# A change to a kernel

A Trainium2 kernel in raw Bass. Each change is traced through the code before it is run; then its result is given, and at the end why.

## The inputs

The reference program's inputs, by name, type and shape:

~~~text
x: float32 [2, 1024, 256]
ctx_512: float32 [2, 64, 128]
g_xattn: float32 [2]
g_ffn: float32 [2]
L0_xattn_ln1_g: float32 [256]
L0_xattn_ln1_b: float32 [256]
L0_xattn_ln2_g: float32 [256]
L0_xattn_ln2_b: float32 [256]
L0_xattn_a1_wq: float32 [16, 256, 32]
L0_xattn_a1_wk: float32 [16, 256, 32]
L0_xattn_a1_wv: float32 [16, 256, 32]
L0_xattn_a1_li1_w: float32 [512, 256]
L0_xattn_a1_li1_b: float32 [256]
L0_xattn_a1_lnx_g: float32 [256]
L0_xattn_a1_lnx_b: float32 [256]
L0_xattn_a1_lny_g: float32 [256]
L0_xattn_a1_lny_b: float32 [256]
L0_xattn_a1_ln3_g: float32 [256]
L0_xattn_a1_ln3_b: float32 [256]
L0_xattn_a1_li2_w: float32 [256, 1024]
L0_xattn_a1_li2_b: float32 [1024]
L0_xattn_a1_li3_w: float32 [1024, 256]
L0_xattn_a1_li3_b: float32 [256]
L0_xattn_a2_wq: float32 [16, 256, 32]
L0_xattn_a2_wk: float32 [16, 128, 32]
L0_xattn_a2_wv: float32 [16, 128, 32]
L0_xattn_a2_li1_w: float32 [512, 256]
L0_xattn_a2_li1_b: float32 [256]
L0_xattn_a2_lnx_g: float32 [256]
L0_xattn_a2_lnx_b: float32 [256]
L0_xattn_a2_lny_g: float32 [128]
L0_xattn_a2_lny_b: float32 [128]
L0_xattn_a2_ln3_g: float32 [256]
L0_xattn_a2_ln3_b: float32 [256]
L0_xattn_a2_li2_w: float32 [256, 1024]
L0_xattn_a2_li2_b: float32 [1024]
L0_xattn_a2_li3_w: float32 [1024, 256]
L0_xattn_a2_li3_b: float32 [256]
L0_ffn_wqkv: float32 [2, 256, 1536]
L0_ffn_q_scale: float32 [2, 64]
L0_ffn_k_scale: float32 [2, 64]
L0_ffn_wo: float32 [2, 512, 256]
L0_ffn_ln_g: float32 [2, 256]
L0_ffn_ln_b: float32 [2, 256]
L0_ffn_w1: float32 [2, 256, 1364]
L0_ffn_b1: float32 [2, 1364]
L0_ffn_w2: float32 [2, 682, 256]
L0_ffn_b2: float32 [2, 256]
L1_xattn_Wq: float32 [256, 256]
L1_xattn_bq: float32 [256]
L1_xattn_Wk: float32 [128, 256]
L1_xattn_bk: float32 [256]
L1_xattn_Wv: float32 [128, 256]
L1_xattn_bv: float32 [256]
L1_xattn_Wo: float32 [256, 256]
L1_xattn_bo: float32 [256]
L1_ffn_norm_weight: float32 [256]
L1_ffn_router_weight: float32 [16, 256]
L1_ffn_router_bias: float32 [16]
L1_ffn_fc1_weight: float32 [16, 1024, 256]
L1_ffn_fc1_bias: float32 [16, 1024]
L1_ffn_fc2_weight: float32 [16, 256, 1024]
L1_ffn_fc2_bias: float32 [16, 256]
~~~

## The kernel

This version passes the check below. Parts that the changes do not touch are left out, as marked.

~~~python
def build(nc, io, out):
    import concourse.bass as bass
    from concourse import mybir
    from collections import namedtuple
    from contextlib import ExitStack
    F32, F16, BF16, U32, I32 = mybir.dt.float32, mybir.dt.float16, mybir.dt.bfloat16, mybir.dt.uint32, mybir.dt.int32
    ALU = mybir.AluOpType
    ACT = mybir.ActivationFunctionType
    X = mybir.AxisListType.X
    P = 128
    B, N, D = io["x"].shape
    TOK = B * N
    NT = TOK // P
    TPB = N // P
    J = 4
    G = NT // J
    GW = J * P
    KD = D // P
    EPS = 1e-5
    def signals(phase, names, last=True):
        sems = []
        for n in names.split():
            sems.append(nc.alloc_semaphore(f"{phase}_{n.lstrip('@')}"))
            if not n.startswith("@"):
                nc.gpsimd.sem_inc(sems[-1], 1)
        if last:
            nc.all_engine_barrier()
        return namedtuple("Signals", names.replace("@", ""))(*sems)
# ... lines 29 to 31 left out
    def sb(name, shape, dt=F32, where=None):
        return (where or stack).enter_context(nc.sbuf_tensor(name, shape, dt))
    def ps(name, shape, where, dt=F32):
        return where.enter_context(nc.psum_tensor(name, shape, dt))
# ... lines 36 to 39 left out
    with stack:
# ... lines 41 to 45 left out
        gate = sb("gate", [P, 4])
        H1, _, D1 = io["L0_xattn_a1_wq"].shape
        HD = H1 * D1
        MC = HD // P
# ... lines 50 to 58 left out
        def tail_weights(c):
# ... lines 60 to 70 left out
            def ahead(sp, sem, name, width, norm):
                count = dealt_rows(sp, sem, w1, io[name + "li1_w"], width)
                sp.dma_start(w2[:], io[name + "li2_w"].rearrange("(k p) n -> p k n", p=P)).then_inc(sem, 16)
                sp.dma_start(w3[:], io[name + "li3_w"].rearrange("(k p) n -> p k n", p=P)).then_inc(sem, 16)
                sp.dma_start(b1[:], rows(io[name + "li1_b"])).then_inc(sem, 16)
                sp.dma_start(b3[:], rows(io[name + "li3_b"])).then_inc(sem, 16)
                if norm:
                    sp.dma_start(ng[:], rows(io["L0_xattn_ln2_g"])).then_inc(sem, 16)
                    sp.dma_start(nb[:], rows(io["L0_xattn_ln2_b"])).then_inc(sem, 16)
                with nc.allow_non_contiguous_dma(reason="small vectors by channel"):
                    sp.dma_start(b2[:], chan(io[name + "li2_b"])).then_inc(sem, 16)
                    sp.dma_start(aff[:, 0, :], chan(io[name + "ln3_g"])).then_inc(sem, 16)
                    sp.dma_start(aff[:, 1, :], chan(io[name + "ln3_b"])).then_inc(sem, 16)
                return count + (144 if norm else 112)
# ... lines 85 to 87 left out
        CT, CD = io["ctx_512"].shape[1:]
        def cross_weights(phase, W, x_affine, y_affine, wq_ap, wk_ap, wv_ap, biases, c):
# ... lines 90 to 98 left out
            def ahead(sp, sem):
                sp.dma_start(y[:], io["ctx_512"].rearrange("b t c -> (b t) c")).then_inc(sem, 16)
                sp.dma_start(wk[:], wk_ap).then_inc(sem, 16)
                sp.dma_start(wv[:], wv_ap).then_inc(sem, 16)
                sp.dma_start(wq[:], wq_ap.rearrange("(k p) n -> p k n", p=P)).then_inc(sem, 16)
                with nc.allow_non_contiguous_dma(reason="small vectors by channel"):
                    if x_affine:
                        sp.dma_start(aff[:, 0, :], chan(x_affine[0])).then_inc(sem, 16)
                        sp.dma_start(aff[:, 1, :], chan(x_affine[1])).then_inc(sem, 16)
                        sp.dma_start(yaff[:, 0:1], chan(y_affine[0])).then_inc(sem, 16)
                        sp.dma_start(yaff[:, 1:2], chan(y_affine[1])).then_inc(sem, 16)
                    if biases:
                        sp.dma_start(bq[:], chan(biases[0])).then_inc(sem, 16)
                        sp.dma_start(bk[:], chan(biases[1])).then_inc(sem, 16)
                if biases:
                    sp.dma_start(bv[:], rows(biases[2])).then_inc(sem, 16)
                return 64 + (64 if x_affine else 0) + (48 if biases else 0)
# ... lines 116 to 134 left out
        with ExitStack() as c:
# ... lines 136 to 154 left out
            zps = [ps(f"zps{k}", [P, GW], c) for k in range(KD)]
# ... lines 156 to 161 left out
            with nc.Block() as block:
# ... lines 163 to 194 left out
                def _(pool):
# ... lines 196 to 200 left out
                    pool.affine_select(out=ident[:], in_=ident[:], compare_op=ALU.not_equal, fill=1.0,
                                       base=0, pattern=[[-1, P]], channel_multiplier=1).then_inc(s.ident_done, 1)
# ... lines 203 to 299 left out
                def _(act):
# ... lines 301 to 310 left out
                    def affine(g):
# ... lines 312 to 314 left out
                        for k in range(KD):
                            act.activation(xTs[g % 2][:, k, :], zps[k][:], ACT.Identity, bias=aff[:, 1, k:k + 1],
                                           scale=aff[:, 0, k:k + 1]).then_inc(s.affine_done, 1)
                        for k in range(KD):
                            act.activation(yTs[g % 2][:, k, :], zps[k][:], ACT.Identity, bias=aff[:, 3, k:k + 1],
                                           scale=aff[:, 2, k:k + 1]).then_inc(s.affine_done, 1)
                    def high_part(g, n):
# ... lines 322 to 325 left out
                        act.activation(parts[:, t, 0, m, :], pps[n % 6][:], ACT.Copy,
                                       scale=SCALE1 if t == 0 else 1.0).then_inc(s.hi_done, 1)
# ... lines 328 to 353 left out
                def _(pe):
# ... lines 355 to 364 left out
                    def project(g, n):
                        pe.wait_ge(s.affine_done, g * 4 + (2 if n < 4 else 4))
                        last = g * 12 + n - 6
                        if last >= 0:
                            if last % 12 < 8:
                                pe.wait_ge(s.lo_done, last // 12 * 8 + last % 12 + 1)
                            else:
                                pe.wait_ge(s.v_done, last // 12 * 4 + last % 12 - 7)
                        if g == 0 and n % 4 == 0:
                            pe.wait_ge((s.wq_in, s.wk_in, s.wv_in)[n // 4], 16)
                        for k in range(KD):
                            if n < 4:
                                mm = pe.matmul(pps[n % 6][:], wq[:, k, n * P:(n + 1) * P], xTs[g % 2][:, k, :],
                                               start=(k == 0), stop=(k == KD - 1))
                            elif n < 8:
                                mm = pe.matmul(pps[n % 6][:], wk[:, k, (n - 4) * P:(n - 3) * P], yTs[g % 2][:, k, :],
                                               start=(k == 0), stop=(k == KD - 1))
                            else:
                                mm = pe.matmul(pps[n % 6][:], yTs[g % 2][:, k, (n - 8) * P:(n - 7) * P], wv[:, k, :],
                                               start=(k == 0), stop=(k == KD - 1))
                        mm.then_inc(s.proj_done, 1)
# ... lines 386 to 392 left out
        with ExitStack() as c:
# ... lines 394 to 399 left out
            after = sb("after", [P, P], F32, c)
# ... lines 401 to 406 left out
            HB = N // 2
# ... lines 408 to 429 left out
            with nc.Block() as block:
# ... lines 431 to 518 left out
                def _(dve):
# ... lines 520 to 536 left out
                    def output(tile):
# ... lines 538 to 540 left out
                        dve.tensor_tensor(ores[:, quad, i * P:(i + 1) * P], wps[:, 1, :], rT[:],
                                          ALU.mult).then_inc(s.out_done, 1)
# ... lines 543 to 586 left out
                def _(pool):
                    pool.memset(after[:], 0.0).then_inc(s.cleared, 1)
                    pool.wait_ge(s.cleared, 1)
                    pool.affine_select(out=after[:], in_=after[:], compare_op=ALU.is_ge, fill=1.0,
                                       base=0, pattern=[[1, P]], channel_multiplier=-1).then_inc(s.after_ready, 1)
# ... lines 592 to 603 left out
                        pool.tensor_tensor(blk, blk, after[:], ALU.mult).then_inc(s.masked, 1)
            release(s)
# ... lines 606 to 612 stand in the diff
            NW = HQ * CT
            NP2 = H // 2
            WIDE = 2 * DK
            NC = P // WIDE
# ... lines 617 to 625 stand in the diff
                nmax = sb(phase + "nmax", [P, 2, H], F32, c)
                NPB = 4
                prob = sb(phase + "prob", [P, NPB, H * CT], F32, c)
                pT = sb(phase + "pT", [P, 2, H * CT], F32, c)
                total = sb(phase + "total", [P, 2, H], F32, c)
                rinv = sb(phase + "rinv", [P, 2, H], F32, c)
                sps = [ps(f"{phase}s{i}", [P, H * CT], c) for i in range(2)]
                zps = ps(phase + "z_ps", [P, KD * P], c)
# ... lines 634 to 640 stand in the diff
                QPAIR = sum(1 for n in range(LEAD_Q + 1) if n % J < MC)
                def z_bank(t):
                    return ops[:, 0:KD * P] if t % 2 and t < ZPAIR else zps[:]
                def q_bank(n):
                    return tps[:] if chunk(n) % 2 and chunk(n) < QPAIR else qps[:]
                def live(t):
                    return 0 <= t < NT
                def chunk(n):
                    return n // J * MC + n % J
                def asked(n):
                    return live(n) and n % J < MC
                START = -LEAD_X - 1
                HALF, HH = P // 2, HQ // 2
# ... lines 654 to 657 left out
                def spot(r):
                    m, place = 2 * r // HQ, 2 * r % HQ
                    return (place // HH * MC * HH + m * HH + place % HH) // 2
# ... lines 661 to 667 stand in the diff
                            pool.wait_ge(s.x_moments, t - ready + 1)
                            pool.tensor_scalar(xvar[:, t:t + 1], xmo[:, t, 1:2], EPS, None, ALU.add).then_inc(s.x_var, 1)
                            pool.wait_ge(s.x_var, t - ready + 1)
                            pool.tensor_tensor(xrs[:, t:t + 1], xvar[:, t:t + 1], power[:, 0:1], ALU.pow).then_inc(s.x_rstd, 1)
                        def share(t):
                            pool.wait_ge(s.rinv_done, t + 1)
                            for half in range(2):
# ... lines 675 to 684 stand in the diff
                    def _(dve):
                        def statistics(t):
                            r = t % AHEAD
                            dve.bn_stats(xst[:, r, :], src(t)).then_inc(s.x_stats, 1)
                            dve.wait_ge(s.x_stats, t - ready + 1)
                            dve.bn_aggr(xmo[:, t, :], xst[:, r, :]).then_inc(s.x_moments, 1)
                        def normalise(t):
# ... lines 692 to 695 left out
                            dve.tensor_scalar(z[:, t % 2, :], src(t), xmo[:, t, 0:1], xrs[:, t:t + 1],
                                              ALU.subtract, ALU.mult).then_inc(s.z_done, 1)
                        def heads(buf):
                            return buf.rearrange("p (h t) -> p h t", h=H)
                        def top(t):
# ... lines 701 to 705 left out
                            dve.tensor_tensor(heads(prob[:, t % NPB, :]), heads(sps[t % 2][:]),
                                              nmax[:, t % 2, :].unsqueeze(2).to_broadcast([P, H, CT]),
# ... lines 708 to 725 left out
                    def _(act):
# ... lines 727 to 731 left out
                        def exponent(t):
                            act.wait_ge(s.prob_ready, t + 1)
                            act.activation(prob[:, t % NPB, :], prob[:, t % NPB, :], ACT.Exp, scale=scale).then_inc(s.exp_done, 1)
                        def outputs(t):
                            act.wait_ge(s.pv_done, t + 1)
# ... lines 737 to 742 stand in the diff
                            if g >= 2:
                                act.wait_ge(s.q_done, (g - 1) * MC)
                            act.copy(xT[:, g % 2, :, j * P:(j + 1) * P],
                                     z_bank(t).rearrange("p (k t) -> p k t", k=KD)).then_inc(s.xT_done, 1)
                        def queries(n):
# ... lines 748 to 751 left out
                            if biases:
                                act.activation(qT[:, g % 2, m, :], q_bank(n), ACT.Identity, bias=bq[:, m:m + 1]).then_inc(s.qT_done, 1)
                            else:
                                act.copy(qT[:, g % 2, m, :], q_bank(n)).then_inc(s.qT_done, 1)
                        for it in range(START, NT + 2):
# ... lines 757 to 763 left out
                                inputs(it + LEAD_X)
                            if live(it - 1):
# ... lines 766 to 771 stand in the diff
                            pe.wait_ge(s.shared, 2 * t + half + 1)
                            if t == 0 and half == 0:
                                pe.wait_ge(s.qT_done, QPAIR)
# ... lines 775 to 784 left out
                            for r in range(NP2 // 2):
                                at = (half * NP2 // 2 + r) * P
                                mm = pe.transpose(turned(t, half)[:, r * P:(r + 1) * P], prob[:, t % NPB, at:at + P], ident[:])
                            mm.then_inc(s.p_turned, 1)
                        def turn_z(t):
                            pe.wait_ge(s.z_done, t + 1)
                            if t >= 2:
                                pe.wait_ge(s.xT_done, t - 1 if t <= ZPAIR else t)
# ... lines 793 to 795 left out
                        def project(n):
                            g, m = n // J, n % J
                            pe.wait_ge(s.xT_done, J * g + J)
                            if chunk(n) >= 2:
                                pe.wait_ge(s.qT_done, chunk(n) - 1 if chunk(n) < QPAIR else chunk(n))
                            for k in range(KD):
                                mm = pe.matmul(q_bank(n), wq[:, k, m * P:(m + 1) * P], xT[:, g % 2, k, :],
                                               start=(k == 0), stop=(k == KD - 1))
                            mm.then_inc(s.q_done, 1)
                        def weigh(t):
                            b = t // TPB
                            pe.wait_ge(s.pT_done, 2 * t + 2)
                            if t == 0:
                                pe.wait_ge(s.xT_done, ZPAIR)
                            else:
                                pe.wait_ge(s.out_done, t)
                            for m in range(MC):
                                for a in range(NC):
                                    r = a * MC + m
                                    mm = pe.matmul(ops[a * WIDE:(a + 1) * WIDE, m * P:(m + 1) * P],
# ... lines 816 to 821 stand in the diff
                            if t >= 2:
                                pe.wait_ge(s.prob_ready, t - 1)
                            for m in range(MC):
                                for e in range(2):
                                    at = (e * MC + m) * HH * CT
                                    mm = pe.matmul(sps[t % 2][:, at:at + HH * CT],
# ... lines 828 to 831 left out
                        for it in range(START, NT - 3):
# ... lines 833 to 836 left out
                            if asked(it + LEAD_Q):
                                project(it + LEAD_Q)
                            if live(it - 1):
                                turn_probs(it - 1, 1)
                            if live(it + LEAD_S):
# ... lines 842 to 853 stand in the diff
                        weigh(NT - 1)
                release(s)
        DEPTH, _, INNER3 = io["L0_ffn_wqkv"].shape
        HL, DL = INNER3 // 3 // io["L0_ffn_q_scale"].shape[1], io["L0_ffn_q_scale"].shape[1]
        INNER = HL * DL
# ... lines 859 to 862 left out
        wo = ores[:, 3, :].rearrange("p (m n) -> p m n", n=D)
# ... lines 864 to 866 left out
        def attention_ahead(l):
            def load(sp, sem):
# ... lines 869 to 873 left out
                sp.dma_start(wo, io["L0_ffn_wo"][l].rearrange("(m p) n -> p m n", p=P)).then_inc(sem, 16)
                return 96
            return load
        def tails_and_cross(weights, cross):
            w1, w2, w3, b1, b3, ng, nb, b2, aff = weights
# ... lines 879 to 881 left out
            H = H1
            HQ = P // D1
            NP2 = H // 2
            WIDE = 2 * D1
            NC = P // WIDE
            HALF, HH = P // 2, HQ // 2
            AHEAD, NPB = 4, 4
            LEAD_X, LEAD_Q, LEAD_S = 11, 7, 3
            with ExitStack() as c:
# ... lines 891 to 913 left out
                kblk = sb("x2kblk", [P, B, MC, HQ, CT], F32, c)
# ... lines 915 to 922 left out
                qT = sb("x2qT", [P, 2, MC, GW], F32, c)
# ... lines 924 to 957 left out
                with nc.Block() as block:
                    @block.sync
                    def _(sp):
                        sp.wait_ge(s1.p3_done, NT)
                        sp.wait_ge(s1.sum2, NT)
                        sp.wait_ge(s1.base_done, NT)
# ... lines 964 to 967 left out
                        sp.wait_ge(s2.p1_done, NT)
                        sp.wait_ge(s.next_in, attention_ahead(0)(sp, s.next_in))
                    @block.gpsimd
                    def _(pool):
                        def base(w, g, j):
                            if g > 0 and j == 0:
                                pool.wait_ge(w.x1_done, g * 2)
                            if w is s2 and g == 0 and j == 0:
                                pool.wait_ge(s2.w_in, W_IN)
                                pool.wait_ge(s1.x1_done, G * 2)
                            pool.tensor_tensor(xb[:, j, :], x0res[:, g * J + j, :], b1[:], ALU.add).then_inc(w.base_done, 1)
# ... lines 979 to 1044 left out
                        def share(t):
# ... lines 1046 to 1050 left out
                        def advance(w, g):
                            first_sums(w, g)
                            if g + 1 < G:
                                bases(w, g + 1)
                            second_sums(w, g)
                            if g + 1 < G:
                                inverse1(w, g + 1)
# ... lines 1058 to 1282 left out
                    def _(act):
                        def normed(w, g):
# ... lines 1285 to 1289 left out
                            for k in range(KD):
                                act.wait_ge(w.z_turned, g * KD + k + 1)
                                act.activation(zT[:, k, :], tps[k], ACT.Identity, bias=aff[:, 1, k:k + 1],
                                               scale=aff[:, 0, k:k + 1]).then_inc(w.zT_done, 1)
# ... lines 1294 to 1301 left out
                        def y_out():
                            act.wait_ge(s.y_turned, 1)
                            act.activation(yT[:], obank[:, 0:P], ACT.Identity, bias=yaff[:, 1:2],
                                           scale=yaff[:, 0:1]).then_inc(s.yT_done, 1)
# ... lines 1306 to 1332 left out
                        def outputs(t):
                            act.wait_ge(s.pv_done, t + 1)
                            at = t % TPB * P
# ... lines 1336 to 1472 left out
                        def project(n):
                            g, m = n // J, n % J
                            pe.wait_ge(s.xT_done, J * g + J)
                            if n == 0:
                                pe.wait_ge(s1.x1_done, G * 2)
                            else:
                                pe.wait_ge(s.qT_done, n)
                            for k in range(KD):
                                mm = pe.matmul(qbank[:], wq[:, k, m * P:(m + 1) * P], xT[:, g % 2, k, :],
                                               start=(k == 0), stop=(k == KD - 1))
                            mm.then_inc(s.q_done, 1)
# ... lines 1484 to 1606 left out
            def ahead(sp, sem, l):
                full = (NF - 1) * P
                w1_rows = io["L0_ffn_w1"][l].rearrange("(k p) n -> p k n", p=P)
                for n in range(2):
                    sp.dma_start(w1[:, :, n * full:(n + 1) * full], w1_rows[:, :, n * HID:n * HID + full]).then_inc(sem, 16)
                with nc.allow_non_contiguous_dma(reason="the last channels of values and gates"):
                    for n in range(2):
                        at = 2 * full + n * P // 2
                        sp.dma_start(w1[:, :, at:at + HID - full], w1_rows[:, :, n * HID + full:(n + 1) * HID]).then_inc(sem, 16)
                sp.dma_start(w2[:, 0:NF - 1, :], io["L0_ffn_w2"][l, 0:full, :].rearrange("(k p) n -> p k n", p=P)).then_inc(sem, 16)
                sp.dma_start(w2[0:HID - full, NF - 1, :], io["L0_ffn_w2"][l, full:HID, :]).then_inc(sem, 16)
                sp.dma_start(b2[:], rows(io["L0_ffn_b2"][l])).then_inc(sem, 16)
                with nc.allow_non_contiguous_dma(reason="small vectors by channel"):
                    for n in range(2):
                        sp.dma_start(b1[:, n, 0:NF - 1], chan(io["L0_ffn_b1"][l, n * HID:n * HID + full])).then_inc(sem, 16)
                        sp.dma_start(b1[n * P // 2:n * P // 2 + HID - full, n, NF - 1:NF],
                                     io["L0_ffn_b1"][l, n * HID + full:(n + 1) * HID].unsqueeze(1)).then_inc(sem, 16)
                    sp.dma_start(aff[:, 0, :], chan(io["L0_ffn_ln_g"][l])).then_inc(sem, 16)
                    sp.dma_start(aff[:, 1, :], chan(io["L0_ffn_ln_b"][l])).then_inc(sem, 16)
                return 208
# ... lines 1627 to 1629 left out
        HB = N + 1
# ... lines 1631 to 1633 left out
        def depth_layers(weights, ffn_ahead, x3_weights, x3_ahead, context):
# ... lines 1635 to 1637 left out
            with ExitStack() as c:
# ... lines 1639 to 1703 left out
                with nc.Block() as block:
# ... lines 1705 to 1726 left out
                    def _(pool):
# ... lines 1728 to 1739 left out
                        pool.affine_select(out=maskf[:, 1, 0, :], in_=maskf[:, 1, 0, :], compare_op=ALU.is_ge, fill=FAR,
                                           base=0, pattern=[[1, P]], channel_multiplier=-1).then_inc(s.built2, 1)
                        for w in range(2):
                            pool.affine_select(out=maskf[:, w, 1, :], in_=maskf[:, w, 1, :], compare_op=ALU.is_ge, fill=FAR,
                                               base=0, pattern=[[-1, P]], channel_multiplier=1).then_inc(s.built2, 1)
                        for b in range(B):
                            pool.memset(xs[0:1, b * TPB, :], 0.0).then_inc(sf[0].first_blank, 1)
                        def scale(t):
# ... lines 1748 to 1764 left out
                        def base(w, g):
                            if g > 0:
                                pool.wait_ge(w.x_done, g * 2)
                            for j in range(J):
                                pool.tensor_tensor(xb[:, j, :], x0res[:, g * J + j, :], b2[:], ALU.add).then_inc(w.base_done, 1)
# ... lines 1770 to 1822 left out
                    def _(dve):
# ... lines 1824 to 1844 left out
                        def keys(t):
                            u = t % U
                            dve.wait_ge(s.qk_turned, t + 1)
                            src = bqk[:, INNER:2 * INNER].rearrange("p (m t) -> p m t", t=P)
# ... lines 1849 to 2022 left out
                    def _(act):
# ... lines 2024 to 2052 left out
                        def shifted(t):
                            b, at = t // TPB, t % TPB * P
# ... lines 2055 to 2057 left out
                        def normed(w, g):
                            if g > 0:
                                act.wait_ge(w.ag_done, g * NF)
                            for k in range(KD):
                                act.wait_ge(w.z_turned, g * KD + k + 1)
                                act.activation(zT[:, k, :], tps(g)[k][:], ACT.Identity, bias=aff[:, 1, k:k + 1],
                                               scale=aff[:, 0, k:k + 1]).then_inc(w.zT_done, 1)
# ... lines 2065 to 2113 left out
                    def _(pe):
                        def shifted_rows(t, k):
                            at = t // TPB * HB + t % TPB * P
# ... lines 2117 to 2194 left out
                        def project_out(t):
                            pe.wait_ge(s.o_done, t + 1)
                            pe.wait_ge(s.h_done, min(t + LEAD_X + 1, NT))
                            for m in range(INNER // P):
                                mm = pe.matmul(bz[:, 0:D], oT[:, m * P:(m + 1) * P], wo[:, m, :],
                                               start=(m == 0), stop=(m == INNER // P - 1))
                            mm.then_inc(s.wo_done, 1)
# ... lines 2202 to 2209 left out
                        def turn_y():
                            pe.wait_ge(x3_in, X3_LOADS)
                            pe.wait_ge(s.x_done, NT)
# ... lines 2213 to 2224 left out
                        def turn(w, g):
                            if g == 1:
                                pe.wait_ge(s.x_done, NT)
# ... lines 2228 to 2232 left out
                            pe.wait_ge(w.z_done, g * J + J)
# ... lines 2234 to 2247 left out
                        def project(w, g, j):
                            if g > 0 and j % 2 == 0:
                                pe.wait_ge(w.x_done, g * 2 - 1 + j // 2)
                            for f, (f0, n) in enumerate(FCH):
                                if j == 0:
                                    pe.wait_ge(w.h_done, g * NF + f + 1)
                                mm = pe.matmul(p3[j // 2][:, j % 2, :], uT[0:n, f, j * P:(j + 1) * P], w2[0:n, f, :],
                                               start=(f == 0), stop=(f == NF - 1))
                            mm.then_inc(w.p3_done, 1)
                        for l in range(DEPTH):
                            s, w = sa[l], sf[l]
                            for it in range(-LEAD_X, NT):
# ... lines 2260 to 2263 left out
                                if l > 0 and it == -1:
                                    for j in range(J):
                                        project(sf[l - 1], G - 1, j)
# ... lines 2267 to 2276 left out
                                if live(it):
                                    project_out(it)
# ... lines 2279 to 2283 left out
                            for g in range(G):
# ... lines 2285 to 2294 left out
                                for j in range(J):
                                    if g + 1 < G or l + 1 == DEPTH:
                                        project(w, g, j)
# ... lines 2298 to 2301 left out
        D3 = D // H3
        MC3 = D // P
        x3_ctx = ExitStack()
        biases3 = (io["L1_xattn_bq"], io["L1_xattn_bk"], io["L1_xattn_bv"])
        x3_weights, x3_ahead = cross_weights("x3", D, None, None, io["L1_xattn_Wq"], io["L1_xattn_Wk"], io["L1_xattn_Wv"],
                                             biases3, x3_ctx)
        HQ3 = P // D3
        probs = sb("la_pr_x3kblk", [P, HL, 2 * P], F32, x3_ctx)
        vblk3 = sb("x3vblk", [P, B, H3 // 2, 2, D3], F32, x3_ctx)
        x3mo = sb("x3xmo", [P, NT, 2], F32, x3_ctx)
        x3var = sb("x3xvar", [P, NT], F32, x3_ctx)
        x3rs = sb("x3xrs", [P, NT], F32, x3_ctx)
        x3_ready = NT - J
        with ExitStack() as weights_stack:
            ffn, ffn_ahead = ffn_weights(weights_stack)
            depth_layers(ffn, ffn_ahead, x3_weights, x3_ahead, (probs, vblk3, x3mo, x3var, x3rs, x3_ready))
        kblk3 = probs[:].rearrange("p h t -> p (h t)").rearrange("p (b m q t) -> p b m q t", b=B, m=MC3, t=CT)
        r_ctx = ExitStack()
# ... lines 2320 to 2325 stand in the diff
        rw = sb("r_rw", [P, KD, 2, 2 * E], F32, r_ctx)
        rb = sb("r_rb", [P, 1], F32, r_ctx)
        pick = sb("r_pick", [P, 3 * P + E + 1], F32, r_ctx)
        def router_ahead(sp, sem):
            count = dealt_rows(sp, sem, wo, io["L1_xattn_Wo"], 2 * D3)
            sp.dma_start(bo[:], rows(io["L1_xattn_bo"])).then_inc(sem, 16)
            sp.dma_start(nw[:], rows(io["L1_ffn_norm_weight"])).then_inc(sem, 16)
            sp.dma_start(rw[:], io["router_wT"].rearrange("(k p) h n -> p k h n", p=P)).then_inc(sem, 16)
            sp.dma_start(rb[:], io["router_b8"].unsqueeze(1)).then_inc(sem, 16)
# ... lines 2335 to 2341 stand in the diff
        assert CAP == P
        token_rows = nc.dram_tensor("token_rows", (TOK, D), F32).ap()
# ... lines 2344 to 2356 left out
        place = sb("place", [P, CAP], F32, moe)
        over = sb("k_over", [P, 2, CAP], F32, moe)
# ... lines 2359 to 2365 stand in the diff
            coef = sb("r_coef", [P, G, J], F32, c)
            h = sb("r_h", [P, 2, J, D], F32, c)
# ... lines 2368 to 2385 left out
            ahead = sb("k_ahead", [P, 1], F32, c)
# ... lines 2387 to 2393 left out
            tps = [ps(f"r_t{i}", [P, GW], c) for i in range(2)]
            p1 = [ps(f"r_p{i}", [P, 2, D], c) for i in range(4)]
# ... lines 2396 to 2402 stand in the diff
                        "@over_done @counted @placed @summed @room_done @ahead_done @eq_done @first_done @left_done @take_done @mine_done "
                        "@bits_done @rest_done @used_done @laned @moved_done @dealt @idx_done")
            with nc.Block() as block:
                @block.sync
                def _(sp):
                    for r in range(RING):
                        sp.dma_start(w1e[:, r, :, :], io["fc1_T"][r].rearrange("(k p) f -> p k f", p=P)).then_inc(s.next_in, 16)
                        sp.dma_start(w2e[:, r, :, :], io["fc2_T"][r].rearrange("(k p) c -> p k c", p=P)).then_inc(s.next_in, 16)
                    for g in range(G):
# ... lines 2412 to 2418 stand in the diff
                    sp.dma_start(b2e[:].rearrange("p e c -> p (e c)"),
                                 io["L1_ffn_fc2_bias"].rearrange("e c -> (e c)").unsqueeze(0).to_broadcast([P, E * D])).then_inc(s.next_in, 16)
                    sp.wait_ge(s.rows_out, 16 * G)
                    sp.wait_ge(s.base_out, 16)
                    sp.wait_ge(s.next_in, 32 + 32 * RING)
                @block.gpsimd
                def _(pool):
                    def base(g):
                        for j in range(J):
                            pool.tensor_tensor(xres[:, g * J + j, :], xres[:, g * J + j, :], gbo[:], ALU.add).then_inc(s.base_done, 1)
                    def coefficients(g):
                        pool.wait_ge(s.moments, g * J + J)
# ... lines 2431 to 2445 stand in the diff
                        pool.indirect_dma_start(out=xe[:, e, :], out_offset=None, in_=token_rows,
                                                in_offset=bass.IndirectOffsetOnAxis(ap=idxT[:, e:e + 1], axis=0)).then_inc(x_in[e], 16)
# ... lines 2448 to 2461 stand in the diff
                            dve.bn_aggr(mom[:, g, j, :], stat[:, j, :]).then_inc(s.moments, 1)
                        if g >= 2:
                            dve.wait_ge(s.row_done, (g - 1) * J)
                        for j in range(J):
                            dve.wait_ge(s.moments, g * J + j + 1)
                            dve.scalar_tensor_tensor(out=h[:, g % 2, j, :], in0=xres[:, g * J + j, :], scalar=mom[:, g, j, 0:1],
                                                     in1=nw[:], op0=ALU.subtract, op1=ALU.mult).then_inc(s.h_done, 1)
# ... lines 2469 to 2475 left out
                    def share_out(g):
# ... lines 2477 to 2481 left out
                        dve.wait_ge(s.row_done, g * J + J)
                        dve.tensor_tensor(row[:, g, :, D:ROW].rearrange("p (h q) e -> p q h e", h=2),
# ... lines 2484 to 2490 stand in the diff
                    shift(0)
                    advance(3)
# ... lines 2493 to 2517 left out
                    def merge(level, src, n):
                        dve.tensor_copy(back[0:n, :], src[n:2 * n, ::-1]).then_inc(s.reversed, 1)
                        dve.wait_ge(s.reversed, level + 1)
                        dve.tensor_tensor(mrg[0][0:n, :], src[0:n, :], back[0:n, :], ALU.max).then_inc(s.merged, 1)
# ... lines 2522 to 2557 left out
                    dve.tensor_tensor(ahead[:], below[:, 1:2], below[:, 0:1], ALU.subtract).then_inc(s.ahead_done, 1)
# ... lines 2559 to 2562 left out
                    dve.scalar_tensor_tensor(out=left[:], in0=ahead[:], scalar=-1.0, in1=room[:], op0=ALU.mult, op1=ALU.add).then_inc(s.left_done, 1)
# ... lines 2564 to 2584 left out
                    dve.wait_ge(s.zeroed, 2)
                    H = CAP // 2
                    dve.scalar_tensor_tensor(out=lane[0][:, H:], in0=place[:], scalar=pick[:, 3 * P + E:3 * P + E + 1], in1=used[:],
                                             op0=ALU.add, op1=ALU.mult).then_inc(s.laned, 1)
                    for n in range(7):
# ... lines 2590 to 2595 left out
                        dve.tensor_tensor(moved[:], a[:, H - sh:H - sh + CAP], a[:, H:], ALU.subtract).then_inc(s.moved_done, 1)
# ... lines 2597 to 2601 left out
                        dve.scalar_tensor_tensor(out=b[:, H:], in0=moved[:], scalar=bits[:, k:k + 1], in1=a[:, H:],
# ... lines 2603 to 2606 left out
                def _(act):
                    def rows_ready(g):
                        act.wait_ge(s.coef_done, g + 1)
                        for j in range(J):
                            act.wait_ge(s.h_done, g * J + j + 1)
                            act.activation(row[:, g, j, 0:D], h[:, g % 2, j, :], ACT.Copy,
                                           scale=coef[:, g, j:j + 1]).then_inc(s.row_done, 1)
                    def turned_rows(g):
                        if g >= 2:
                            act.wait_ge(s.lgT_done, g - 1)
                        for k in range(KD):
                            act.wait_ge(s.row_turned, g * KD + k + 1)
                            act.copy(xT[:, g % 2, k, :], tps[k][:]).then_inc(s.xT_done, 1)
# ... lines 2620 to 2632 left out
                        if g + 1 < G:
                            turned_rows(g + 1)
                        exponent(g)
# ... lines 2636 to 2643 stand in the diff
                            for k in range(KD):
                                mm = pe.matmul(p1[g % 2 * 2 + j // 2][:, j % 2, :], ores[:, t // TPB * MC3 + k, at:at + P], wo[:, k, :],
                                               start=(k == 0), stop=(k == KD - 1))
                            mm.then_inc(s.p1_done, 1)
                    def turn_rows(g):
                        pe.wait_ge(s.row_done, g * J + J)
                        if g > 0:
                            pe.wait_ge(s.xT_done, g * KD)
# ... lines 2652 to 2655 left out
                    def route(g):
                        pe.wait_ge(s.xT_done, g * KD + KD)
# ... lines 2658 to 2664 left out
                    def turn_logits(g):
                        pe.wait_ge(s.lgT_out, g + 1)
                        if g > 0:
                            pe.wait_ge(s.shifted, g)
                        q = slice(32 * g, 32 * g + 32)
# ... lines 2670 to 2688 stand in the diff
                    pe.wait_ge(s.shifted, G)
                    pe.matmul(plg[:].rearrange("p a e -> p (a e)")[:, 0:E], lane[1][:, CAP // 2:], pick[:, 3 * P:3 * P + E],
                              start=True, stop=True).then_inc(s.dealt, 1)
            release(s)
        with ExitStack() as c:
# ... lines 2694 to 2711 left out
            bx = [ps(f"bx{i}", [P, D], c) for i in range(2)]
            bh = [ps(f"bh{i}", [P, FC, P], c) for i in range(2)]
            by = [ps(f"by{i}", [P, D], c) for i in range(2)]
            p_in = [nc.alloc_semaphore(f"e_p_in{i}") for i in range(E)]
            s = signals("e", "@w_in0 @w_in1 @w_in2 @w_in3 @turned @xT_done @fc1_done @gelu_done "
# ... lines 2717 to 2720 left out
            with nc.Block() as block:
# ... lines 2722 to 2755 left out
                def _(dve):
                    def tokens(e):
# ... lines 2758 to 2760 left out
                        dve.tensor_copy(xeT[:, e % 2, :], bx[e % 2][:]).then_inc(s.xT_done, 1)
# ... lines 2762 to 2793 left out
                    def coefficients():
# ... lines 2795 to 2806 left out
                        dve.tensor_scalar(coef[:], coef[:], gate[:, 3:4], None, ALU.mult).then_inc(s.coef_done, 1)
# ... lines 2808 to 2880 left out
def shape_constants(tokens=1024, dim=64, window=128):
# ... lines 2882 to 2886 left out
    base = ((half + np.float32(0.4 * dim)) / np.float32(1.4 * dim)).astype(np.float32)
    power = (t - tokens // 2) / np.float32(window // 2)
    scale = (base[None, :] ** power[:, None]).astype(np.float32)
# ... lines 2890 to 2900 left out
    before = same & (seg[:, None] < seg[None, :])
# ... lines 2902 to 2905 left out
def kernel(**inputs):
# ... lines 2907 to 2927 left out
    for name, a in given.items():
        arrays["in_" + name] = a
        io[name] = nc.dram_tensor("in_" + name, a.shape, mybir.dt.from_np(a.dtype), kind="ExternalInput").ap()
# ... lines 2931 to 2933 left out
~~~

## The check

Each version is built for the chip and then run in the instruction-level simulator with its race detector on. The run must end, and the outputs must be finite and agree with the reference within bounds. A version can fail by a data race, a semaphore race, a deadlock, NaN or inf, wrong values, a read of memory that it has not written, or a refusal by the build. The simulator fills memory that was never written with NaN and refuses most reads of bytes that still belong to an earlier tile. The race detector takes semaphore waits and drains, with what follows from them, as order. Queue order serves between TensorE's matmuls and transposes, except in the row-tile case below; on another engine it does not order a compute instruction's write after an earlier compute instruction's read, whatever the distance. It also counts as data races, when nothing orders them, two engines on one PSUM bank and 32-partition quadrant, reads included; two matmuls from different row tiles of one tiling mode into one bank and quadrant; and two Pool instructions in which different Q7 cores both read or both write the same 16 partitions, the cores being counted from each operand's start partition. A wait on an engine's compute instruction covers its earlier compute instructions. Most reads of SBUF or PSUM bytes last written under another tensor's name are refused, padding included.

## Change 1, to the kernel above

~~~diff
--- before.py
+++ after.py
@@ -606,7 +606,7 @@
         release(landed)
         qkctx.close()
         vctx.close()
-        def cross_attention(phase, H, DK, src, res, weights, context, biases, scale, ahead):
+        def cross_attention(phase, H, DK, src, res, weights, context, following, biases, scale, ahead):
             W = H * DK
             MC = W // P
             HQ = P // DK
@@ -617,9 +617,11 @@
             LEAD_X, LEAD_Q, LEAD_S = 9, 5, 3
             _, wq, _, _, _, _, bq, _, _ = weights
             kblk, vblk, xmo, xvar, xrs, ready = context
+            wo, bo, gbo, carried, loads = following
             with ExitStack() as c:
                 AHEAD = 4
                 xst = sb(phase + "xst", [P, AHEAD, 6], F32, c)
+                share_of = sb(phase + "share", [P, 2, D], F32, c)
                 z = sb(phase + "z", [P, 2, D], F32, c)
                 xT = sb(phase + "xT", [P, 2, KD, GW], F32, c)
                 qT = sb(phase + "qT", [P, 2, MC, GW], F32, c)
@@ -634,7 +636,7 @@
                 qps = ps(phase + "q_ps", [P, GW], c)
                 ops = ps(phase + "o_ps", [P, 512], c)
                 tps = ps(phase + "t_ps", [P, 512], c)
-                s = signals(phase, "@next_in @x_stats @x_moments @x_var "
+                s = signals(phase, "@next_in @gbo_done @base_done @w_done @w_out @advanced @x_stats @x_moments @x_var "
                             "@x_rstd @z_done @z_turned @xT_done @q_done @qT_done @scores @max_done @prob_ready @exp_done "
                             "@p_turned @pT_done @pv_done @totalled @rinv_done @shared @out_done")
                 ZPAIR = LEAD_X - 1
@@ -661,7 +663,8 @@
                 with nc.Block() as block:
                     @block.sync
                     def _(sp):
-                        sp.wait_ge(s.next_in, ahead(sp, s.next_in))
+                        assert ahead(sp, s.next_in) == loads
+                        sp.wait_ge(s.next_in, loads)
                     @block.gpsimd
                     def _(pool):
                         def inverse_deviation(t):
@@ -675,10 +678,24 @@
                                 part = prob[:, t % NPB, half * 512:(half + 1) * 512].rearrange("p (h t) -> p h t", h=H // 2)
                                 pool.tensor_tensor(part, part, rinv[:, t % 2, half * H // 2:(half + 1) * H // 2].unsqueeze(2)
                                                    .to_broadcast([P, H // 2, CT]), ALU.mult).then_inc(s.shared, 1)
+                        def base(t):
+                            pool.wait_ge(s.z_done, t + 1)
+                            pool.tensor_tensor(src(t), src(t), gbo[:], ALU.add).then_inc(s.base_done, 1)
+                        def advance(t):
+                            pool.wait_ge(s.base_done, t + 1)
+                            pool.wait_ge(s.w_out, t + 1)
+                            pool.tensor_tensor(src(t), src(t), share_of[:, t % 2, :], ALU.add).then_inc(s.advanced, 1)
+                        pool.wait_ge(s.next_in, loads)
+                        pool.tensor_scalar(gbo[:], bo[:], gate[:, 1:2], None, ALU.mult).then_inc(s.gbo_done, 1)
+                        pool.wait_ge(s.gbo_done, 1)
+                        for t in range(carried):
+                            base(t)
                         for t in range(ready, LEAD_X + AHEAD):
                             inverse_deviation(t)
                         for t in range(NT):
                             share(t)
+                            if 8 <= t < 8 + carried:
+                                advance(t - 8)
                             if live(t + LEAD_X + AHEAD):
                                 inverse_deviation(t + LEAD_X + AHEAD)
                     @block.vector
@@ -737,6 +754,12 @@
                             at = t % TPB * P
                             act.copy(res[:, t // TPB * MC:(t // TPB + 1) * MC, at:at + P],
                                      ops[:, 0:MC * P].rearrange("p (m t) -> p m t", m=MC)).then_inc(s.out_done, 1)
+                        def output_share(t):
+                            act.wait_ge(s.w_done, t + 1)
+                            if t >= 2:
+                                act.wait_ge(s.advanced, t - 1)
+                            act.activation(share_of[:, t % 2, :], (qps if t % 2 else zps)[:, 0:D], ACT.Copy,
+                                           scale=gate[:, 1:2]).then_inc(s.w_out, 1)
                         def inputs(t):
                             g, j = t // J, t % J
                             act.wait_ge(s.z_turned, t + 1)
@@ -766,6 +789,10 @@
                                 evacuate(it - 1, 1)
                             if asked(it + LEAD_Q):
                                 queries(it + LEAD_Q)
+                            if 7 <= it < 13:
+                                output_share(it - 7)
+                            if it in (14, 15):
+                                output_share(it - 8)
                     @block.tensor
                     def _(pe):
                         def turn_probs(t, half):
@@ -816,6 +843,20 @@
                                                    vblk[:, b, r, :, :].rearrange("p q d -> p (q d)"),
                                                    pT[:, t % 2, spot(r) * P:(spot(r) + 1) * P], start=True, stop=True)
                             mm.then_inc(s.pv_done, 1)
+                        def project_out(t):
+                            if t == 0:
+                                pe.wait_ge(s.xT_done, NT)
+                                pe.wait_ge(s.next_in, loads)
+                            if t == 1:
+                                pe.wait_ge(s.qT_done, G * MC)
+                            pe.wait_ge(s.out_done, t + 1)
+                            if t >= 2:
+                                pe.wait_ge(s.w_out, t - 1)
+                            at = t % TPB * P
+                            for k in range(MC):
+                                mm = pe.matmul((qps if t % 2 else zps)[:, 0:D], res[:, t // TPB * MC + k, at:at + P], wo[:, k, :],
+                                               start=(k == 0), stop=(k == MC - 1))
+                            mm.then_inc(s.w_done, 1)
                         def score(t):
                             b, g, j = t // TPB, t // J, t % J
                             pe.wait_ge(s.qT_done, MC * (g + 1))
@@ -842,12 +883,16 @@
                                 score(it + LEAD_S)
                             if live(it - 1):
                                 weigh(it - 1)
+                            if 7 <= it < 13:
+                                project_out(it - 7)
                         for t in (NT - 4, NT - 3):
                             turn_probs(t, 0)
                             turn_probs(t, 1)
                             weigh(t)
+                        project_out(6)
                         turn_probs(NT - 2, 0)
                         turn_probs(NT - 2, 1)
+                        project_out(7)
                         turn_probs(NT - 1, 0)
                         weigh(NT - 2)
                         turn_probs(NT - 1, 1)
@@ -2320,6 +2365,10 @@
         E = io["L1_ffn_router_bias"].shape[0]
         wo = sb("r_wo", [P, KD, D], F32, r_ctx)
         bo = sb("r_bo", [P, D], F32, r_ctx)
+        gbo = sb("r_gbo", [P, D], F32, r_ctx)
+        CARRIED = 8
+        FIRST = CARRIED // J
+        ROUTER_LOADS = 16 * (P // (2 * D3)) + 80
         nw = sb("r_nw", [P, D], F32, r_ctx)
         SEG = P // E
         SEGW = TOK // SEG
@@ -2335,7 +2384,7 @@
             sp.dma_start(pick[:], io["pick"]).then_inc(sem, 16)
             return count + 80
         cross_attention("x3", H3, D3, lambda t: xres[:, t, :], ores, x3_weights,
-                        (kblk3, vblk3, x3mo, x3var, x3rs, x3_ready), biases3, D3 ** -0.5, router_ahead)
+                        (kblk3, vblk3, x3mo, x3var, x3rs, x3_ready), (wo, bo, gbo, CARRIED, ROUTER_LOADS), biases3, D3 ** -0.5, router_ahead)
         FE = io["L1_ffn_fc1_bias"].shape[1]
         CAP = max(1, -(-TOK // E))
         ROW = D + E
@@ -2359,7 +2408,6 @@
         used = sb("k_used", [P, CAP], F32, moe)
         least = sb("k_least", [P, 1], F32, moe)
         with ExitStack() as c:
-            gbo = sb("r_gbo", [P, D], F32, c)
             stat = sb("r_stat", [P, J, 6], F32, c)
             mom = sb("r_mom", [P, G, J, 2], F32, c)
             var = sb("r_var", [P, G, J], F32, c)
@@ -2396,7 +2444,7 @@
             plg = ps("r_lgps", [P, J, E], c)
             plt = ps("r_ltps", [P, SEGW], c)
             sums = p1[0][:, 0, 0:3]
-            s = signals("r", "@zeroed @base_out @gbo_done @base_done @p1_done @x_done @stats @moments @var_done "
+            s = signals("r", "@zeroed @base_out @base_done @p1_done @x_done @stats @moments @var_done "
                         "@coef_done @h_done @row_done @row_turned @xT_done @lgT_done @lgT_out @lg_turned "
                         "@top_done @shifted @exp_done @den_done @rden_done @probs_done @rows_out "
                         "@next_in @best_done @found @removed @reversed @merged @sorted @in_blocks @met @low_done @low_turned @least0 @spread "
@@ -2412,7 +2460,7 @@
                         sp.wait_ge(s.row_done, g * J + J)
                         sp.dma_start(token_rows.rearrange("(t p) c -> p t c", p=P)[:, g * J:(g + 1) * J, :],
                                      row[:, g, :, 0:D]).then_inc(s.rows_out, 16)
-                    sp.wait_ge(s.x_done, G * J)
+                    sp.wait_ge(s.x_done, G * J - CARRIED)
                     sp.dma_start(out.rearrange("b (t p) c -> p (b t) c", p=P), xres[:]).then_inc(s.base_out, 16)
                     with nc.allow_non_contiguous_dma(reason="biases by channel"):
                         sp.dma_start(b1e[:], io["L1_ffn_fc1_bias"].rearrange("e (k p) -> p e k", p=P)).then_inc(s.next_in, 16)
@@ -2431,15 +2479,12 @@
                         pool.tensor_scalar(var[:, g, :], mom[:, g, :, 1], 1.0 + EPS, EPS * EPS, ALU.mult, ALU.add).then_inc(s.var_done, 1)
                         pool.wait_ge(s.var_done, g + 1)
                         pool.tensor_tensor(coef[:, g, :], var[:, g, :], power[:, 0:J], ALU.pow).then_inc(s.coef_done, 1)
-                    pool.wait_ge(s.gbo_done, 1)
-                    base(0)
+                    base(FIRST)
                     for i in range(2):
                         pool.memset(lane[i][:, 0:CAP // 2], 0.0).then_inc(s.zeroed, 1)
-                    base(1)
+                    base(FIRST + 1)
                     for g in range(G):
                         coefficients(g)
-                        if g + 2 < G:
-                            base(g + 2)
                     pool.wait_ge(s.idx_done, 1)
                     pool.wait_ge(s.rows_out, 16 * G)
                     for e in range(2):
@@ -2448,14 +2493,15 @@
                 @block.vector
                 def _(dve):
                     def advance(g):
-                        for j in range(J):
+                        for j in range(J if g >= FIRST else 0):
                             t = g * J + j
-                            dve.wait_ge(s.p1_done, g * J + j // 2 * 2 + 2)
-                            dve.wait_ge(s.base_done, t + 1)
+                            dve.wait_ge(s.p1_done, t // 2 * 2 + 2 - CARRIED)
+                            dve.wait_ge(s.base_done, t + 1 - CARRIED)
                             dve.scalar_tensor_tensor(out=xres[:, t, :], in0=p1[g % 2 * 2 + j // 2][:, j % 2, :], scalar=gate[:, 1:2],
                                                      in1=xres[:, t, :], op0=ALU.mult, op1=ALU.add).then_inc(s.x_done, 1)
                         for j in range(J):
-                            dve.wait_ge(s.x_done, g * J + j + 1)
+                            if g >= FIRST:
+                                dve.wait_ge(s.x_done, g * J + j + 1 - CARRIED)
                             dve.bn_stats(stat[:, j, :], xres[:, g * J + j, :]).then_inc(s.stats, 1)
                         for j in range(J):
                             dve.wait_ge(s.stats, g * J + j + 1)
@@ -2484,7 +2530,6 @@
                                           ex[:].rearrange("p (q h) e -> p q h e", h=2),
                                           rden[:].rearrange("p (q h) -> p q h", h=2).unsqueeze(3).to_broadcast([P, 2, 2, E]),
                                           ALU.mult).then_inc(s.probs_done, 1)
-                    dve.tensor_scalar(gbo[:], bo[:], gate[:, 1:2], None, ALU.mult).then_inc(s.gbo_done, 1)
                     advance(0)
                     advance(1)
                     advance(2)
@@ -2636,8 +2681,6 @@
                 @block.tensor
                 def _(pe):
                     def project(g):
-                        if g >= 2:
-                            pe.wait_ge(s.x_done, (g - 1) * J)
                         for j in range(J):
                             t = g * J + j
                             at = t % TPB * P
@@ -2670,19 +2713,16 @@
                         for j in range(SEGW // P):
                             mm = pe.transpose(plg[:, 2 * j:2 * j + 2, :], logits[q, j * P:(j + 1) * P], ident[q, q])
                         mm.then_inc(s.lg_turned, 1)
-                    project(0)
-                    project(1)
-                    project(2)
+                    project(FIRST)
+                    project(FIRST + 1)
                     turn_rows(0)
                     for g in range(G):
                         route(g)
-                        if g == 0:
-                            project(3)
                         if g + 1 < G:
                             turn_rows(g + 1)
                         turn_logits(g)
                     pe.wait_ge(s.counted, 1)
-                    pe.wait_ge(s.x_done, G * J)
+                    pe.wait_ge(s.x_done, G * J - CARRIED)
                     pe.matmul(p1[0][:, 0, 0:2], pick[:, 0:P], cnt[:], start=True, stop=True)
                     pe.matmul(p1[0][:, 0, 2:3], pick[:, P:2 * P], cnt[:, 0:1], start=True, stop=True).then_inc(s.summed, 1)
                     pe.wait_ge(s.laned, 8)
~~~

### Trace

**Step 1. Hunks in order.**
- `cross_attention` gains `following`, unpacked as `wo, bo, gbo, carried, loads`.
- New SBUF tensor `share_of` [P, 2, D], plus five new semaphores `gbo_done base_done w_done w_out advanced`.
- SP asserts the load count, then waits for it.
- Pool: waits for loads, forms `gbo`, runs `base(0..7)`, and runs `advance(t - 8)` in the share loop.
- ACT: `output_share`, from `zps`/`qps` into `share_of`.
- PE: `project_out`, writing `zps`/`qps`, in the loop and the tail.
- Caller: `gbo` moves to `r_ctx`; `CARRIED = 8`, `FIRST`, `ROUTER_LOADS`.
- Router phase: `gbo_done` goes, groups 0 and 1 are no longer projected, and the counts drop by CARRIED.

**Step 2. Sizes.** `g * 4 + 2` for the affine pairs gives KD = 2, so D = 256. The old calls `project(0)` to `project(3)` and the 32-row slices by g give G = 4 and NT = 16. For x3, MC = 2. The slices of 512 in `share` give H * CT = 1024. ZPAIR = 8. QPAIR counts n = 0, 1, 4, 5, which is 4. `ready` is 12.

**Step 3. Does the load count agree?** `router_ahead` returns `count + 80`, five further DMAs of 16. `ROUTER_LOADS = 16 * (P // (2 * D3)) + 80` supposes one DMA per strip of width 2*D3 in `dealt_rows`, whose body is left out. The layout of `weigh`, NC = P // WIDE strips with `r = a * MC + m`, fits one DMA per strip. A mismatch would be a build assertion, but nothing printed points to one.

**Step 4. Pool's start.** `gbo` reads `bo` after `next_in >= loads`, and `gate[:, 1:2]`, which the old code read in the same role; its writer is left out. All operands are fp32 in SBUF. `base(t)` overwrites `src(t)` after `z_done >= t + 1`. Does another reader of xres[t] remain? Normalise(t) is the covered reader. Statistics inside x3 begin at `ready` = 12, so tiles 0..7 have no `bn_stats` here.

Can Pool stall the others by sitting in `base(7)`? It needs normalise(7), hence only early z turns. `turn_z(7)` stands at it = -2, while the first `shared` wait is `turn_probs(0)` at it = 1. The first x_rstd from this phase is for tile 12, needed later still. Nothing before z_done 8 depends on Pool.

**Step 5. PE writes zps.** `project_out(0)` at it = 7 waits `xT_done >= 16`. Turn_z(15) was issued at it = 6 and ACT's `inputs(15)` is also at it = 6, so the wait is reachable and covers every ACT read of zps. For t = 2 the wait is `w_out >= 1`, the read of share 0 from the same bank. For t = 6 it is `w_out >= 5`. Each reuse is two tiles apart and ordered.

**Step 6. PE writes qps.** The last queries are n = 12 (it = 7) and n = 13 (it = 8). `project_out(1)` stands at the end of it = 8, after `project(13)`, and waits `qT_done >= 8`. ACT runs `queries(13)` at it = 8 before `output_share(1)`. Could a tail `turned(t, half)` use qps? Its definition is left out. The printed part ties it to tps through the QPAIR wait. After score(15) the sps banks have no later score, which would explain the tail's order, but this stays unseen.

**Step 7. Operands.** `res[:, t // TPB * MC + k, at:at + P]` was written by `outputs(t)`, and `out_done >= t + 1` orders it. Later outputs write other columns. The output is 256 fp32, within one bank; two matmuls run with start on k = 0 and stop on k = 1. ACT reads PSUM and writes SBUF with a [P, 1] scale, the form `rows_ready` already uses. The PSUM skill page permits this ScalarE read.

**Step 8. Is there a cycle ACT, Pool, PE?** A middle trip, it = 9: ACT's `evacuate(8, 1)` precedes `output_share(2)`. That evacuation follows turn_probs(8, 1), which waited for share(8). `output_share(2)` waits `advanced >= 1`, which is Pool's advance(0) right after share(8), itself waiting for w_out 1 from ACT it = 7. PE up to project_out(0) needs shares only up to tile 6. So it proceeds.

Last trips: `output_share(6)` at it = 14 needs project_out(6), placed after weigh(13). Weigh(13) needs the evacuations of tile 13, which ACT performs before it, and output 12. It also needs advanced 5, which is Pool t = 12. `output_share(7)` at it = 15 needs project_out(7), after turn_probs(14), thus share(14). Pool reaches share(14) after advance(5), needing w_out 6 from it = 12. Advance(6) needs w_out 7, which needs no share beyond 13. Advance(7) follows share(15). No cycle.

**Step 9. share_of.** ACT overwrites slot t % 2 after `advanced >= t - 1`, which is advance(t - 2). Pool's advance waits on base_done and w_out, so its read after its own write is by semaphore. All Pool operands start at partition 0.

**Step 10. Router counts.** t = 8: p1_done 8 + 2 - 8 = 2, base_done 1. t = 11: 4 and 4. t = 15: 8 and 8. PE produces 8 p1_done, Pool 8 base_done, DVE 8 x_done. SP and PE wait for 16 - 8 = 8. Group 2 uses p1[0], p1[1] and group 3 uses p1[2], p1[3], so the removed x_done wait in `project` has no reuse left to guard. `sums` in p1[0] is written after x_done 8.

**Step 11. Does the dropped x_done wait leave stat open?** Group 1's `bn_stats(stat[:, j])` overwrites what group 0's `bn_aggr` read, and DVE queue order does not order this. Formerly x_done lay between. In group 0 the h loop runs `dve.wait_ge(s.moments, g * J + j + 1)`, reaching 4 before group 1 starts. That covers all four `bn_aggr`, so the pair is ordered.

**Step 12. Crossing the block.** DVE reads xres[0..7] with no wait in the new phase, after Pool's last advance in x3. The old `project(0)` and `project(1)` read ACT's `ores` outputs across the same boundary with no wait of their own, and the phase ends with the Block and `release(s)`, whose body is left out. `gbo` keeps its name and lives in `r_ctx`, so `base(2)` reads its own bytes. Deadlock in the router: Pool does base(2), base(3), then coefficients; DVE's advance(2) needs row_done 4, from coefficients(0) after moments 4. It flows.

**Step 13. Space and values.** x3 grows by 2 KiB for share_of and 1 KiB for gbo; the total cannot be formed. The sum is still (x + gate*bo) + gate*p, each product rounded once as before, so routing should not shift.

**Step 14. Weighing.** No fault is established. The riskiest new access is the reuse of zps and qps by `project_out`, closed by `pe.wait_ge(s.xT_done, NT)`, `pe.wait_ge(s.qT_done, G * MC)` and `pe.wait_ge(s.w_out, t - 1)`. What remains is unseen: `dealt_rows`, `turned` and the writer of `gate`. The forecast is that the version passes.

Verdict before the run: it passes the check (chance of passing: 87 in 100).

### Result

The version passed the check. It also gave the right result on a Trainium2 chip.

## Why change 1 passed

A near version failed with a data race:

~~~text
PsumBankConflict: PSUM bank conflict (core 0): Activation READ(x3z_ps) and the earlier PE WRITE(x3z_ps) both use PSUM bank 4, partitions 0-31, and nothing orders them: the earlier instruction is PE instruction #6756 and engine Activation is only synchronized with PE instructions through #6746.
Prior Instruction I-20445 :  PE Matmult out=[dt.float32@x3z_ps_set+256:[[512, 128], [1, 256]]] in=[dt.float32@r_wo_set+256:[[512, 128], [1, 256]], dt.float32@ores_set+1920:[[8192, 128], [1, 128]]] start_tensor_calc=False stop_tensor_calc=True tile_size=(128, 128) tile_position=(0, 0)  update:S[x3_w_done]++1
[cut]
~~~

From that version to this one:

~~~diff
--- before.py
+++ after.py
@@ -633,5 +633,5 @@
                 rinv = sb(phase + "rinv", [P, 2, H], F32, c)
                 sps = [ps(f"{phase}s{i}", [P, H * CT], c) for i in range(2)]
-                zps = ps(phase + "z_ps", [P, 512], c)
+                zps = ps(phase + "z_ps", [P, KD * P], c)
                 qps = ps(phase + "q_ps", [P, GW], c)
                 ops = ps(phase + "o_ps", [P, 512], c)
@@ -643,5 +643,5 @@
                 QPAIR = sum(1 for n in range(LEAD_Q + 1) if n % J < MC)
                 def z_bank(t):
-                    return ops[:, 0:KD * P] if t % 2 and t < ZPAIR else zps[:, 0:KD * P]
+                    return ops[:, 0:KD * P] if t % 2 and t < ZPAIR else zps[:]
                 def q_bank(n):
                     return tps[:] if chunk(n) % 2 and chunk(n) < QPAIR else qps[:]
@@ -759,5 +759,5 @@
                             if t >= 2:
                                 act.wait_ge(s.advanced, t - 1)
-                            act.activation(share_of[:, t % 2, :], zps[:, t % 2 * D:(t % 2 + 1) * D], ACT.Copy,
+                            act.activation(share_of[:, t % 2, :], (qps if t % 2 else zps)[:, 0:D], ACT.Copy,
                                            scale=gate[:, 1:2]).then_inc(s.w_out, 1)
                         def inputs(t):
@@ -848,4 +848,6 @@
                                 pe.wait_ge(s.xT_done, NT)
                                 pe.wait_ge(s.next_in, loads)
+                            if t == 1:
+                                pe.wait_ge(s.qT_done, G * MC)
                             pe.wait_ge(s.out_done, t + 1)
                             if t >= 2:
@@ -853,5 +855,5 @@
                             at = t % TPB * P
                             for k in range(MC):
-                                mm = pe.matmul(zps[:, t % 2 * D:(t % 2 + 1) * D], res[:, t // TPB * MC + k, at:at + P], wo[:, k, :],
+                                mm = pe.matmul((qps if t % 2 else zps)[:, 0:D], res[:, t // TPB * MC + k, at:at + P], wo[:, k, :],
                                                start=(k == 0), stop=(k == MC - 1))
                             mm.then_inc(s.w_done, 1)
~~~

The easiest break is the PSUM bank shared by neighbouring tiles. `project_out(t)` waits only `pe.wait_ge(s.w_out, t - 1)`, which covers the ACT read of tile t-2. At t = 7 tile t-1 may still be being read, so with this wait it must lie in another bank. `(qps if t % 2 else zps)[:, 0:D]` ensures that, in both the matmul and `output_share`.

The near version put both tiles in halves of one `zps` of 512 fp32, which is one 2 KiB bank. Its message names a PE write at offset 256 with `ores` offset 1920. With N = 1024 that is 1024 + 7 * 128, so it is `project_out(7)`, k = 1. The ACT read is not named but is likely `output_share(6)`, which waits `w_done` only up to tile 6. The eight transposes of `turn_probs(NT - 2, ...)` and two matmuls also span #6746 to #6756, if only these are counted.

The rule comes from the message and the PSUM page: two engines may not use one bank and quadrant unordered, even at disjoint columns.

Moving odd tiles to `qps` needs the last query reads finished. `pe.wait_ge(s.qT_done, G * MC)`, which is 8, gives that. No run shows the version without that wait.

The trace in hindsight. The forecast was right. Step 5 decided it, with step 6: each bank is reused two tiles apart behind `w_out >= t - 1`, and `qT_done >= 8` guards the first use of `qps`. It did not say that the neighbouring tile's unordered read is safe only because it is in the other bank; its "two tiles apart" implies it. Step 7 is inexact where it names `rows_ready` as the form already used: that call has ACT.Copy and the [P, 1] scale, but it reads `h` in SBUF, not PSUM; the activations in `affine` read PSUM with a [P, 1] scale. Recounted: p1_done 2, 4, 8 for t = 8, 11, 15; `advanced` 5 at Pool t = 12.

Left-out lines carried step 3 (`dealt_rows`), step 4 (the writer of `gate`), step 6 (`turned`), step 8 (where output 12 stands) and step 12 (`release`). The passing run settles these for the check, the load-count assertion among them, and the chip's result was right.

To carry over. When a matmul output is double-buffered and the producer waits only for the read of two tiles back, check that the two buffers lie in different PSUM banks, not in two halves of one. Where a buffer is borrowed from another stage, check the wait for that stage's last read.
